# A change to a kernel

A Trainium2 kernel in raw Bass. Each change is traced through the code before it is run; then its result is given, and at the end why.

## The inputs

From the reference program:

~~~python
kernel_name = 'mk_adj_preln_d1_adj_256_d006ec'
_drawn_inputs = setup_inputs
def setup_inputs(seed: int = 0):
    np.random.seed(seed)
    _w = jnp.asarray
    def _rec_inputs():
        import jax
        import jax.numpy as jnp
        _gk = jax.random.key(seed)
        x = -0.000929 + 1 * jax.random.normal(jax.random.fold_in(_gk, 1), (8192, 256), jnp.float32)
        _a = jax.random.bernoulli(jax.random.fold_in(_gk, 2), 0.00390625, (8192, 8192))
        _a = jnp.logical_or(_a, jnp.swapaxes(_a, -1, -2))
        _a = jnp.logical_or(_a, jnp.eye(8192, dtype=bool))
        _af = _a.astype(jnp.float32)
        _af = _af * jax.random.uniform(jax.random.fold_in(_gk, 3), (8192, 8192), jnp.float32, 0.05, 1)
        adj = _af
        return x, adj
    x, adj = _rec_inputs()
    def _L0_gnn_setup():
        import jax, jax.numpy as jnp
        import numpy as np
        N = 4096
        IN = 256
        H = 8
        D = 32
        ALPHA = 0.2
        key = jax.random.key(seed)
        ks = jax.random.split(key, 9)
        xav = lambda k, sh: jax.random.normal(k, sh, jnp.float32) * np.float32(np.sqrt(2.0 / (sh[0] + sh[-1])))
        return {'x': jax.random.normal(ks[0], (N, IN), jnp.float32), 'adj_matrix': jax.random.uniform(ks[1], (N, N), jnp.float32), 'W': xav(ks[2], (H * D, IN)), 'We': xav(ks[3], (H, 1)), 'be': jnp.zeros((H,), jnp.float32), 'a_src': xav(ks[4], (H, D)), 'a_dst': xav(ks[5], (H, D)), 'Wr': xav(ks[6], (H * D, IN)), 'br': jnp.zeros((H * D,), jnp.float32)}
    _L0_gnn_all = _L0_gnn_setup()
    _L0_gnn_in = {k: v for k, v in _L0_gnn_all.items() if k in ('W', 'We', 'be', 'a_src', 'a_dst', 'Wr', 'br', )}
    del _L0_gnn_all
    return {
        "x": x,
        "adj": adj,
        "L0_gnn_W": _L0_gnn_in["W"],
        "L0_gnn_We": _L0_gnn_in["We"],
        "L0_gnn_be": _L0_gnn_in["be"],
        "L0_gnn_a_src": _L0_gnn_in["a_src"],
        "L0_gnn_a_dst": _L0_gnn_in["a_dst"],
        "L0_gnn_Wr": _L0_gnn_in["Wr"],
        "L0_gnn_br": _L0_gnn_in["br"],
    }
def setup_inputs(seed=0):
    import zlib
    import numpy as np
    out = dict(_drawn_inputs(seed))
    spreads = {'L0_gnn_be': (0.0, 0.8), 'L0_gnn_br': (0.0, 0.1)}
    factors = {'L0_gnn_We': 4.996, 'L0_gnn_a_src': 3.188}
    for name, (base, spread) in spreads.items():
        noise = np.random.default_rng([zlib.crc32(name.encode()), seed]).standard_normal(out[name].shape)
        drawn = base * np.exp(spread * noise) if base else spread * noise
        out[name] = jnp.asarray(drawn.astype(out[name].dtype))
    for name, factor in factors.items():
        out[name] = (out[name] * factor).astype(out[name].dtype)
    return out
~~~

## The kernel

This version passes the check below. Parts that the changes do not touch are left out, as marked.

~~~python
import concourse.bass as bass
from concourse import mybir
from contextlib import ExitStack
F32 = mybir.dt.float32
BF16 = mybir.dt.bfloat16
I32 = mybir.dt.int32
ALU = mybir.AluOpType
ACT = mybir.ActivationFunctionType
AX = mybir.AxisListType
RMAX = bass.bass_isa.ReduceOp.max
P = 128
N, C = 8192, 256
H, D = 8, 32
CK = C // P
SLOPE = 0.2
RATIO = SLOPE / (1.0 - SLOPE)
EPS = 1e-5
T = N // P
XL = 8
IB = 1024
NIB = N // IB
NI = IB // P
JT = 2
JC = JT * P
NQ = N // JC
SLOTS = 4
RAW = 2
HALVES = 4 * JT
PR = 8
U = H
HW = D + 3
HX = H * HW + H
BIG = 2.0 ** 100
TINY = 2.0 ** -70
LO, HI = 1e-30, 1e18
T_TOP, T_DEEP = 20.0, 80.0
HB = IB // 512
G = P // D
def gat_layer(nc, x, adj, W, We, be, a_src, a_dst, Wr, br, out):
    ctx = ExitStack()
    with ctx:
        def sb(name, shape, dt=F32):
            return ctx.enter_context(nc.sbuf_tensor(name, shape, dt))
        def sem(name):
            return ctx.enter_context(nc.semaphore(name))
        table_dram = nc.dram_tensor("table_dram", [N, HX], F32).ap()
        plain_dram = nc.dram_tensor("plain_dram", [N, C], F32).ap()
        resid_dram = nc.dram_tensor("resid_dram", [N, C], F32).ap()
        ssrc_dram = nc.dram_tensor("ssrc_dram", [H, N], F32).ap()
        raw = sb("raw", [P, RAW, NI, JC])
        pen = sb("pen", [P, NI, JC], BF16)
        adjT = sb("adjT", [P, 2, 2, JT, IB])
        ps = sb("ps", [P, PR, JT, IB])
        srow = sb("srow", [P, H, IB])
        table = sb("table", [P, SLOTS, JT, HX])
        resid = sb("resid", [P, NI, C])
        result = sb("result", [P, NI, C])
        sums = sb("sums", [P, H // G + 1, IB])
        rsum = sb("rsum", [P, NI * H])
        worst = sb("worst", [P, 1])
# ... lines 61 to 64 left out
        inlo = sb("inlo", [P, NI * H])
        inrange = sb("inrange", [P, NI * H])
        fine = sb("fine", [P, NI * H])
# ... lines 68 to 71 left out
        w_mag = sb("w_mag", [P, H])
        w_scale = sb("w_scale", [P, H])
        w_over = sb("w_over", [P, H])
        w_neg = sb("w_neg", [P, H], I32)
        be_all = sb("be_all", [P, H])
        tmax = sb("tmax", [P, H])
        smin = sb("smin", [P, H])
        tmin = sb("tmin", [P, H])
        ends = sb("ends", [P, 3 * H])
        ends_all = sb("ends_all", [P, 3 * H])
        slope_t = sb("slope_t", [P, H])
        low = sb("low", [P, H])
        high = sb("high", [P, H])
        shift = sb("shift", [P, H])
        rowmax = ps[:, 0:H // JT, :, :].rearrange("p s j i -> p (s j) i")
        top = ps[:, H // JT:2 * H // JT, :, :].rearrange("p s j i -> p (s j) i")
# ... lines 88 to 92 left out
        def part(n):
            used[0] += n
            assert used[0] <= H * IB
            return pool[:, used[0] - n:used[0]]
# ... lines 97 to 115 left out
        tt = part(2 * H).rearrange("p (s h) -> p s h", s=2)
        et = part(2 * H).rearrange("p (s h) -> p s h", s=2)
        tab = part(2 * HX).rearrange("p (s n) -> p s n", s=2)
        hp = part(2 * (C + 2 * H)).rearrange("p (s c) -> p s c", s=2)
        rs = part(2 * C).rearrange("p (s c) -> p s c", s=2)
        ssT = part(2 * P).rearrange("p (s c) -> p s c", s=2)
        banks = [ctx.enter_context(nc.psum_tensor(f"bank{i}", [P, 512], F32)) for i in range(8)]
        NUM = [banks[0:HB], banks[HB:2 * HB]]
        DEN = banks[2 * HB:3 * HB]
        TB = banks[6:8]
# ... lines 126 to 150 left out
        et_ready = sem("et_ready")
# ... lines 152 to 158 left out
        shift_step = sem("shift_step")
# ... lines 160 to 164 left out
        tb_filled = sem("tb_filled")
        kept = sem("kept")
        srow_here = [sem(f"srow_here{h}") for h in range(H)]
        resid_here = sem("resid_here")
        max_ready = sem("max_ready")
        sum_ready = sem("sum_ready")
        p_ready = sem("p_ready")
        p_free = sem("p_free")
        sums_kept = sem("sums_kept")
        sums_turned = sem("sums_turned")
        rsum_ready = sem("rsum_ready")
        scaled = sem("scaled")
        result_ready = sem("result_ready")
# ... lines 178 to 197 left out
        LAST = NIB * NQ + 1
        def exact_count(ib, sweep, jq):
            return ib * (2 * NQ) + sweep * NQ + jq
        def if_again(eng, exact_pass):
            eng.wait_ge(flag_ready, 1)
            flag = eng.value_load(again_flag[0:1, 0:1], min_val=0, max_val=1)
            with eng.If(flag == 1):
                exact_pass()
        block = ctx.enter_context(nc.Block())
        @block.sync
        def _(sp):
            sp.dma_start(wsb[:, 0], W.rearrange("(o p) k -> p o k", p=P)).then_inc(w_here, 16)
            sp.dma_start(wsb[:, 1], Wr.rearrange("(o p) k -> p o k", p=P)).then_inc(w_here, 16)
            sp.dma_start(acol[:, :, 0], a_dst.rearrange("(o g) d -> (g d) o", o=CK),
                         allow_slow_non_contiguous=True).then_inc(small_here, 16)
            sp.dma_start(acol[:, :, 1], a_src.rearrange("(o g) d -> (g d) o", o=CK),
                         allow_slow_non_contiguous=True).then_inc(small_here, 16)
            sp.dma_start(w_all[:, :], We.rearrange("h a -> a h").partition_broadcast(P)).then_inc(small_here, 16)
            sp.dma_start(w_col[0:H, :], We).then_inc(small_here, 16)
# ... lines 217 to 233 left out
            def load_adj(ib, jq, q, s):
                sp.wait_ge(tb_filled, (q + 1) * HALVES)
                sp.dma_start(raw[:, s % RAW], adj[bass.ds(ib * IB, IB), bass.ds(jq * JC, JC)]
                             .rearrange("(n p) j -> p n j", p=P)).then_inc(adj_here[s % RAW], 16)
            def load_table(jq, q, s):
                sp.wait_ge(step_free, q + 1)
                sp.dma_start(table[:, s], table_dram[bass.ds(jq * JC, JC), :]
                             .rearrange("(n p) c -> p n c", p=P)).then_inc(table_here[s], 16)
# ... lines 242 to 268 left out
        def _(gp):
# ... lines 270 to 291 left out
            gp.wait_ge(smax_ready, 1)
            gp.partition_all_reduce(ends_all[:, :], ends[:, :], P, RMAX).then_inc(smax_spread, 1)
            gp.wait_ge(again_ready, 1)
            gp.partition_all_reduce(again_all[:, :], again[:, :], P, RMAX).then_inc(again_spread, 1)
            def exact_pass():
                gp.wait_ge(fast_done, 1)
                with gp.Fori(0, NIB) as ib:
                    gp.wait_ge(rowmax_ready, ib + 1)
                    gp.sem_inc(rowmax_spread, 1)
                    for h in range(H):
                        gp.partition_all_reduce(top[:, h, :], rowmax[:, h, :], P, RMAX).then_inc(rowmax_spread, 1)
            if_again(gp, exact_pass)
        @block.scalar
        def _(act):
            act.sem_inc(hp_stored, 32)
            act.wait_ge(wT_done, 1)
            for k in range(CK):
                nc.scalar.activation(wall[:, k, 0:C], flip[0][:, k * C:(k + 1) * C], ACT.Copy)
                nc.scalar.activation(wall[:, k, C + 2 * H:], flip[1][:, k * C:(k + 1) * C], ACT.Copy)
                nc.scalar.activation(wall[:, k, C:C + 2 * H], projA[0][:, k * 2 * H:(k + 1) * 2 * H],
                                     ACT.Copy).then_inc(wT_kept, 1)
            act.wait_ge(rstd_done, 1)
            nc.scalar.activation(rstd[:, :], nmr[:, :], ACT.Sqrt).then_inc(rstd_done, 1)
            act.wait_ge(norm_ready, 1)
            def normal(t, k):
                act.wait_ge(xn_free, t + 1)
                act.wait_ge(norm_ready, 1)
                if isinstance(t, int):
                    row, r, m = xs[:, t, :], rstd[:, t:t + 1], nmr[:, t:t + 1]
                else:
                    row = xs[:, bass.ds(t, 1), :].rearrange("p a c -> p (a c)")
                    r, m = rstd[:, bass.ds(t, 1)], nmr[:, bass.ds(t, 1)]
                nc.scalar.activation(xn[:, k, :], row, ACT.Relu, bias=m, scale=r).then_inc(xn_ready, 1)
            def keep_h(t, k):
                act.wait_ge(proj_read, t + 1)
                act.wait_ge(proj_done, t + 1)
                act.wait_ge(hp_stored, 16 * t + 16)
                nc.scalar.activation(hp[:, k, :], projA[k][:, 0:C + 2 * H], ACT.Copy).then_inc(hp_ready, 1)
            def flipped(t, k):
                act.wait_ge(proj_read, t + 1)
                act.wait_ge(flip_done, t + 1)
                nc.scalar.activation(hnT[:, k], flip[k][:, 0:C].rearrange("p (k i) -> p k i", k=CK),
                                     ACT.Copy).then_inc(hnT_ready, 1)
            def factor(t, k):
                act.wait_ge(t_ready, t + 1)
                nc.scalar.activation(et[:, k, :], tt[:, k, :], ACT.Exp).then_inc(et_ready, 1)
            normal(0, 0)
            normal(1, 1)
            flipped(0, 0)
            with act.Fori(0, T // 2 - 1) as it:
                for k in range(2):
                    normal(it * 2 + k + 2, k)
# ... lines 344 to 354 left out
            act.wait_ge(xb_ready, T)
            def load_srow(ib, h):
                act.dma_start(srow[:, h:h + 1, :], ssrc_dram[h:h + 1, bass.ds(ib * IB, IB)].partition_broadcast(P))\
                   .then_inc(srow_here[h], 16)
            def load_resid(ib):
                act.dma_start(resid[:, :, :], resid_dram[bass.ds(ib * IB, IB), :]
                              .rearrange("(n p) c -> p n c", p=P)).then_inc(resid_here, 16)
            def store_result(ib, before=0):
                act.wait_ge(result_ready, ib + (before + 1))
                act.dma_start(out[bass.ds(ib * IB, IB), :].rearrange("(n p) c -> p n c", p=P),
                              result[:, :, :]).then_inc(out_done, 16)
            for h in range(H):
                load_srow(0, h)
            load_resid(0)
            act.wait_ge(shift_ready, 1)
            def keep(q, a, n):
                sign, j, half = n // (2 * JT), n // 2 % JT, n % 2
                act.wait_ge(tb_filled, q * HALVES + n + 1 + RAW * HALVES)
                nc.scalar.activation(adjT[:, a, sign, j, half * 512:half * 512 + 512], TB[n % 2][:, :],
                                     ACT.Copy).then_inc(kept, 1)
            def exp(q, h):
                act.wait_ge(sum_ready, q * U + h + 1)
                nc.scalar.activation(ps[:, h], ps[:, h], ACT.Exp, bias=shift[:, h:h + 1],
                                     scale=w_scale[:, h:h + 1]).then_inc(p_ready, 1)
            def keep_sums(ib):
                act.wait_ge(p_free, (ib + 1) * (NQ * U) + PR)
                for n, bank in enumerate(NUM[0] + NUM[1] + DEN):
                    ins = nc.scalar.activation(sums[:, n // HB, n % HB * 512:(n % HB + 1) * 512], bank[:, :],
                                               ACT.Copy)
                ins.then_inc(sums_kept, 1)
            def group(ib, it, end=False, before=None):
                for s in range(SLOTS):
                    q = ib * NQ + it * SLOTS + s
                    for h in range(H):
                        exp(q, h)
                        if before is not None and s == 0 and h == 0:
                            keep_sums(before)
                        if end and s == SLOTS - 1:
                            load_srow((ib + 1) % NIB, h)
                        for n in range(2 * h, min(2 * h + 2, HALVES)):
                            keep(q + 1, (s + 1) % 2, n)
            last = NQ // SLOTS - 1
            for n in range(HALVES):
                keep(0, 0, n)
            group(0, 0)
# ... lines 400 to 411 left out
            def exact_pass():
                act.wait_ge(fast_done, 1)
                with act.Fori(0, NIB) as ib:
# ... lines 415 to 420 left out
                    with act.Fori(0, NQ) as jq:
                        for n in range(HALVES):
                            keep(exact_count(ib, 1, jq) + LAST, 0, n)
                        for h in range(H):
                            for j in range(JT):
                                act.wait_ge(edge_ready, (ib * NQ + jq) * (U * JT) + h * JT + j + 1)
                                nc.scalar.activation(edge[:, j, :], edge[:, j, :], ACT.Exp,
                                                     scale=w_mag[:, h:h + 1]).then_inc(edge_p, 1)
                    keep_sums(ib + NIB)
                    load_resid(ib)
# ... lines 431 to 433 left out
        def _(dve):
            v = nc.vector
            dve.sem_inc(proj_read, 2)
            dve.sem_inc(scaled, 4 * HB)
            dve.sem_inc(stored, 16)
            dve.sem_inc(out_done, 16)
            v.memset(fine[:, :], 1.0)
            v.memset(tmax[:, :], -3.0e38)
            v.memset(tmin[:, :], 3.0e38)
            v.memset(smin[:, :], 3.0e38).then_inc(smax_step, 1)
            dve.wait_ge(small_here, 16 * 6)
            dve.wait_ge(amat_zero, 1)
            for o in range(CK):
                for g in range(P // D):
                    for m in range(2):
                        h = o * (P // D) + g
                        ins = v.tensor_copy(amat[g * D:(g + 1) * D, o, m * H + h:m * H + h + 1],
                                            acol[g * D:(g + 1) * D, o, m:m + 1])
            ins.then_inc(amat_ready, 1)
            v.tensor_scalar(w_neg[:, :], w_all[:, :], 0.0, None, ALU.is_lt)
            v.scalar_tensor_tensor(w_col_abs[0:H, :], w_col[0:H, :], -1.0, w_col[0:H, :], ALU.mult, ALU.max)
            v.scalar_tensor_tensor(w_abs[:, :], w_all[:, :], -1.0, w_all[:, :], ALU.mult, ALU.max)\
             .then_inc(wsgn_step, 1)
            dve.wait_ge(wsgn_step, 1)
            v.tensor_scalar(w_col_mag[0:H, :], w_col_abs[0:H, :], TINY, None, ALU.max)
            v.tensor_scalar(w_mag[:, :], w_abs[:, :], TINY, None, ALU.max).then_inc(wsgn_step, 1)
            dve.wait_ge(wsgn_step, 2)
            v.tensor_scalar(w_scale[:, :], w_mag[:, :], 1.0 - SLOPE, None, ALU.mult)
            v.reciprocal(w_col_inv[0:H, :], w_col_mag[0:H, :])
            v.reciprocal(w_abs[:, :], w_mag[:, :]).then_inc(wsgn_step, 1)
            dve.wait_ge(wsgn_step, 3)
            v.tensor_scalar(w_col_over[0:H, :], w_col_inv[0:H, :], -1.0, None, ALU.mult)
            v.tensor_scalar(w_over[:, :], w_abs[:, :], -1.0, None, ALU.mult).then_inc(wsgn_step, 1)
            dve.wait_ge(wsgn_step, 4)
            for t in range(T):
# ... lines 469 to 474 left out
            dve.wait_ge(aggr_done, T)
            v.tensor_scalar(nmr[:, :], mv[:, :, 1], EPS, None, ALU.add).then_inc(rstd_done, 1)
            dve.wait_ge(rstd_done, 2)
            v.reciprocal(rstd[:, :], rstd[:, :]).then_inc(rstd_done, 1)
            dve.wait_ge(rstd_done, 3)
            v.scalar_tensor_tensor(nmr[:, :], mv[:, :, 0], -1.0, rstd[:, :], ALU.mult, ALU.mult)\
             .then_inc(norm_ready, 1)
            def rest(t, k):
                dve.wait_ge(hp_ready, t + 1)
                v.tensor_tensor(tt[:, k, :], hp[:, k, C:C + H], be_all[:, :], ALU.add).then_inc(t_ready, 1)
                dve.wait_ge(smax_step, t + 1)
                v.tensor_tensor(smin[:, :], hp[:, k, C + H:C + 2 * H], smin[:, :], ALU.min)
                v.tensor_tensor(tmin[:, :], hp[:, k, C:C + H], tmin[:, :], ALU.min)
                v.tensor_tensor(tmax[:, :], hp[:, k, C:C + H], tmax[:, :], ALU.max).then_inc(smax_step, 1)
                dve.wait_ge(stored, 48 * t + 16)
                v.tensor_scalar(ssT[0:H, k, :], projB[k][0:H, C:C + P], w_col_over[0:H, :], None, ALU.mult)
                dve.wait_ge(xb_ready, t + 1)
                v.tensor_tensor(rs[:, k, :], projB[k][:, 0:C], xb[:, k, :], ALU.add)
                dve.wait_ge(t_ready, t + 1)
                v.tensor_tensor(tab[:, k, H * HW:], tt[:, k, :], w_over[:, :], ALU.mult)
            def heads(t, k):
                dve.wait_ge(et_ready, t + 1)
                rows = tab[:, k, 0:H * HW].rearrange("p (h d) -> p h d", h=H)
                v.tensor_copy(rows[:, :, D + 1], et[:, k, :])
                v.tensor_tensor(rows[:, :, 0:D], hp[:, k, 0:C].rearrange("p (h d) -> p h d", h=H),
                                et[:, k, :].unsqueeze(2).to_broadcast([P, H, D]), ALU.mult).then_inc(tab_ready, 1)
                dve.wait_ge(tab_ready, t + 1)
                dve.sem_inc(proj_read, 1)
# ... lines 503 to 508 left out
                rest(it * 2 + 2, 0)
            heads(T - 2, 0)
            rest(T - 1, 1)
            heads(T - 1, 1)
            dve.wait_ge(smax_step, T + 1)
            v.tensor_scalar(ends[:, H:2 * H], smin[:, :], -1.0, None, ALU.mult)
            v.scalar_tensor_tensor(ends[:, 2 * H:], tmin[:, :], -1.0, be_all[:, :], ALU.mult, ALU.subtract)
            v.tensor_tensor(ends[:, 0:H], tmax[:, :], be_all[:, :], ALU.add).then_inc(smax_ready, 1)
            dve.wait_ge(smax_spread, 1)
            v.tensor_scalar(slope_t[:, :], ends_all[:, 0:H], SLOPE, None, ALU.mult).then_inc(shift_step, 1)
            v.tensor_scalar(inlo[:, 0:H], ends_all[:, 0:H], T_TOP, None, ALU.is_le).then_inc(fine_step, 1)
            dve.wait_ge(fine_step, 1)
            v.scalar_tensor_tensor(fine[:, 0:H], ends_all[:, 2 * H:], T_DEEP, inlo[:, 0:H], ALU.is_le, ALU.mult)\
             .then_inc(range_step, 3)
            dve.wait_ge(shift_step, 1)
            v.scalar_tensor_tensor(low[:, :], ends_all[:, H:2 * H], 1.0 - SLOPE, slope_t[:, :], ALU.mult, ALU.add)\
             .then_inc(shift_step, 1)
            dve.wait_ge(shift_step, 2)
            v.tensor_tensor(high[:, :], low[:, :], ends_all[:, 0:H], ALU.max).then_inc(shift_step, 1)
            dve.wait_ge(shift_step, 3)
            v.tensor_scalar(shift[:, :], high[:, :], -1.0, None, ALU.mult).then_inc(shift_ready, 1)
            which = [v.value_load(w_neg[0:1, h:h + 1], min_val=0, max_val=1) for h in range(H)]
            def penalise(q, s):
                dve.wait_ge(adj_here[s % RAW], q * (16 // RAW) + 16 - (s % RAW) * (16 // RAW))
                if not (isinstance(q, int) and q == 0):
                    dve.wait_ge(tb_filled, q * HALVES + RAW * HALVES)
                v.tensor_scalar(pen[:, :, :], raw[:, s % RAW], 0.0, -BIG, ALU.is_le, ALU.mult).then_inc(pen_ready, 1)
            def signed(s, h):
                return adjT[:, s % 2, bass.ds(which[h], 1)].rearrange("p a j i -> p (a j) i")
            def maximum(q, s, h):
                dve.wait_ge(p_free, q * U + h + 1)
                for j in range(JT):
                    ins = v.scalar_tensor_tensor(
                        ps[:, h, j], srow[:, h, :], table[:, s, j, H * HW + h:H * HW + h + 1],
                        adjT[:, s % 2, bass.ds(which[h], 1), j, :].rearrange("p a i -> p (a i)"), ALU.add, ALU.max)
                ins.then_inc(max_ready, 1)
            def exponent(q, s, h):
                dve.wait_ge(max_ready, q * U + h + 1)
                v.scalar_tensor_tensor(ps[:, h], signed(s, h), RATIO, ps[:, h], ALU.mult, ALU.add)\
                 .then_inc(sum_ready, 1)
            def finish(ib):
                dve.wait_ge(sums_turned, ib + 1)
                dve.wait_ge(range_step, ib * 3 + 3)
                for b in range(HB):
                    n = NI // HB * H
                    den = DEN[b][:, :].rearrange("p (n g x) -> p n x g", n=NI // HB, g=G)[:, :, 0:H // G, :]
                    v.reciprocal(rsum[:, b * n:(b + 1) * n].rearrange("p (n r g) -> p n r g", r=H // G, g=G), den)\
                     .then_inc(rsum_ready, 1)
                dve.wait_ge(out_done, ib * 16 + 16)
                dve.wait_ge(rsum_ready, (ib + 1) * HB)
                for k, bank in enumerate(NUM[0] + NUM[1]):
                    rows = result[:, 2 * k:2 * k + 2, :].rearrange("p n (r g d) -> p (n r) g d", g=G, d=D)
                    acc = bank[:, :].rearrange("p (m g d) -> p m g d", g=G, d=D)
                    over = rsum[:, k * 2 * H:(k + 1) * 2 * H].rearrange("p (m g) -> p m g", g=G)
                    for g in (0, 2):
                        v.tensor_tensor(rows[:, :, g:g + 2, :], acc[:, :, g:g + 2, :],
                                        over[:, :, (g + 2) % G:(g + 2) % G + 2].unsqueeze(3)
                                        .to_broadcast([P, 4, 2, D]), ALU.mult).then_inc(scaled, 1)
                v.tensor_scalar(inlo[:, :], rsum[:, :], HI, None, ALU.is_le).then_inc(range_step, 1)
                dve.wait_ge(range_step, ib * 3 + 4)
                v.scalar_tensor_tensor(inrange[:, :], rsum[:, :], LO, inlo[:, :], ALU.is_ge, ALU.mult)\
                 .then_inc(range_step, 1)
                dve.wait_ge(range_step, ib * 3 + 5)
                v.tensor_tensor(fine[:, :], fine[:, :], inrange[:, :], ALU.mult).then_inc(range_step, 1)
                dve.wait_ge(scaled, (ib + 2) * 4 * HB)
                dve.wait_ge(resid_here, (ib + 1) * 16)
                v.tensor_tensor(result[:, :, :], result[:, :, :], resid[:, :, :], ALU.add).then_inc(result_ready, 1)
            def group(ib, it, start=False, first=False, finishing=None):
                for s in range(SLOTS):
                    q = ib * NQ + it * SLOTS + s
                    dve.wait_ge(table_here[s], q * (16 // SLOTS) + (16 - s * (16 // SLOTS)))
                    for h in range(H):
                        if h == 0:
                            dve.wait_ge(kept, (q + 2) * HALVES)
                        if first and s == 0:
                            dve.wait_ge(srow_here[h], ib * 16 + 16)
                        maximum(q, s, h)
                        if h:
                            exponent(q, s, h - 1)
                        elif not (start and s == 0):
                            exponent(q - 1, s - 1, U - 1)
                        if h == 0:
                            penalise(q + 1, s + 1)
                    if finishing is not None and s == 0:
                        finish(finishing)
            penalise(0, 0)
            group(0, 0, start=True, first=True)
            with dve.Fori(0, NIB - 1) as ib:
                with dve.Fori(1, NQ // SLOTS) as it:
                    group(ib, it)
                group(ib + 1, 0, first=True, finishing=ib)
            with dve.Fori(1, NQ // SLOTS) as it:
                group(NIB - 1, it)
            exponent(NIB * NQ - 1, SLOTS - 1, U - 1)
            finish(NIB - 1)
            dve.wait_ge(range_step, NIB * 3 + 3)
            v.tensor_reduce(worst[:, :], fine[:, :], AX.X, ALU.min).then_inc(fine_step, 1)
            dve.wait_ge(fine_step, 2)
            v.tensor_scalar(again[:, :], worst[:, :], 0.5, None, ALU.is_lt).then_inc(again_ready, 1)
            dve.wait_ge(again_spread, 1)
            v.tensor_copy(again_flag[:, :], again_all[:, :]).then_inc(flag_ready, 1)
            def exact_pass():
                dve.wait_ge(fast_done, 1)
                def mask(n):
                    dve.wait_ge(exact_adj, n * 16 + 16)
                    v.tensor_scalar(pen[:, :, :], raw[:, 0], 0.0, -BIG, ALU.is_le, ALU.mult).then_inc(exact_pen, 1)
                    dve.wait_ge(exact_table, n * 16 + 16)
                    dve.wait_ge(exact_plain, n * 16 + 16)
                    dve.wait_ge(kept, (n + (LAST + 2)) * HALVES)
                def adj_of(h, j):
                    return adjT[:, 0, bass.ds(which[h], 1), j, :].rearrange("p a i -> p (a i)")
                def t_over(h, j):
                    return table[:, 0, j, H * HW + h:H * HW + h + 1]
                with dve.Fori(0, NIB) as ib:
                    dve.wait_ge(result_ready, ib + NIB)
                    v.memset(rowmax[:, :, :], -3.0e38).then_inc(rowmax_step, H)
                    with dve.Fori(0, NQ) as jq:
                        mask(exact_count(ib, 0, jq))
                        for j in range(JT):
                            for h in range(H):
                                dve.wait_ge(rowmax_step, (ib * (NQ * JT + 1) + jq * JT) * H + j * H + h + 1)
                                v.scalar_tensor_tensor(rowmax[:, h, :], adj_of(h, j), t_over(h, j), rowmax[:, h, :],
                                                       ALU.subtract, ALU.max).then_inc(rowmax_step, 1)
                        dve.wait_ge(rowmax_step, (ib * (NQ * JT + 1) + jq * JT) * H + (JT + 1) * H)
                        dve.sem_inc(exact_used, 1)
                    dve.sem_inc(rowmax_ready, 1)
                    for h in range(H):
                        dve.wait_ge(rowmax_spread, ib * (H + 1) + h + 2)
                        dve.wait_ge(srow_here[h], ib * 16 + (NIB + 2) * 16)
                        v.tensor_tensor(rowmax[:, h, :], top[:, h, :], srow[:, h, :], ALU.subtract).then_inc(top_step, 1)
                        dve.wait_ge(top_step, ib * (3 * H + 1) + h * 3 + 1)
                        v.scalar_tensor_tensor(rowmax[:, h, :], rowmax[:, h, :], SLOPE, rowmax[:, h, :],
                                               ALU.mult, ALU.max).then_inc(top_step, 1)
                        dve.wait_ge(top_step, ib * (3 * H + 1) + h * 3 + 2)
                        v.scalar_tensor_tensor(top[:, h, :], top[:, h, :], -BIG / 2, rowmax[:, h, :],
                                               ALU.is_gt, ALU.mult).then_inc(top_step, 1)
                    dve.wait_ge(top_step, ib * (3 * H + 1) + 3 * H)
                    dve.sem_inc(top_step, 1)
# ... lines 647 to 665 left out
        def _(pe):
# ... lines 667 to 686 left out
            def flip_x(t, k):
                pe.wait_ge(xn_ready, t + 1)
                for c in range(CK):
                    ins = nc.tensor.transpose(flip[k][:, c * P:(c + 1) * P], xn[:, k, c * P:(c + 1) * P], eye[:, :])
                ins.then_inc(flip_done, 1)
            def project(t, k):
                pe.wait_ge(hnT_ready, t + 1)
# ... lines 694 to 701 left out
                for c in range(CK):
                    ins = mm(projB[k][0:H, C:C + P], wall[:, c, C + H:C + 2 * H], hnT[:, k, c, :],
                             start=(c == 0), stop=(c == CK - 1))
                ins.then_inc(proj_done, 1)
            flip_x(0, 0)
            with pe.Fori(0, T // 2 - 1) as it:
# ... lines 708 to 713 left out
            def flip_half(q, s, n):
                sign, j, half = n // (2 * JT), n // 2 % JT, n % 2
                pe.wait_ge(kept, q * HALVES + n + 7)
                bank = TB[n % 2]
                for c in range(4):
                    at = slice(c * P, (c + 1) * P)
                    mm(bank[:, at], pen[:, half * 4 + c, j * P:(j + 1) * P], eye_bf[:, :],
                       start=True, stop=False, skip_group_check=True)
                    ins = mm(bank[:, at], raw[:, s % RAW, half * 4 + c, j * P:(j + 1) * P],
                             (minus_eye if sign else eye)[:, :], start=False, stop=True, skip_group_check=True)
                ins.then_inc(tb_filled, 1)
            def clear_sums(ib):
                pe.wait_ge(scaled, (ib + 1) * 4 * HB)
                for bank in NUM[0] + NUM[1] + DEN:
                    mm(bank[:, :], zeros[:, 0:P], zeros[:, :], start=True, stop=False, skip_group_check=True)
            def turn_sums(ib):
                pe.wait_ge(sums_kept, ib + 1)
                for n in range(NI):
                    bank = (NUM[0] + NUM[1])[n // 2]
                    for r in range(H // G):
                        nc.tensor.transpose(bank[:, n % 2 * C + r * P:n % 2 * C + (r + 1) * P],
                                            sums[:, r, n * P:(n + 1) * P], eye[:, :])
                    b = n // (NI // HB)
                    ins = nc.tensor.transpose(DEN[b][:, n % (NI // HB) * P:(n % (NI // HB) + 1) * P],
                                              sums[:, H // G, n * P:(n + 1) * P], eye[:, :])
                ins.then_inc(sums_turned, 1)
            pe.wait_ge(tab_ready, T)
            pe.wait_ge(pen_ready, 1)
            for n in range(HALVES):
                flip_half(0, 0, n)
            with pe.Fori(0, NIB) as ib:
                clear_sums(ib)
                with pe.Fori(0, NQ // SLOTS) as it:
                    for s in range(SLOTS):
                        q = ib * NQ + it * SLOTS + s
                        for h in range(H):
                            if h == 0:
                                pe.wait_ge(pen_ready, q + 2)
                            for n in range(2 * h, min(2 * h + 2, HALVES)):
                                flip_half(q + 1, s + 1, n)
                            if h % 2:
                                pe.wait_ge(p_ready, q * U + h + 1)
                                for j in range(JT):
                                    for b in range(HB):
                                        at = slice(b * 512, (b + 1) * 512)
                                        for m in (h - 1, h):
                                            g = m % G * D
                                            mm(NUM[m // G][b][g:g + D, :], table[:, s, j, m * HW:m * HW + D],
                                               ps[:, m, j, at], start=False, stop=False, skip_group_check=True)
                                        for m in (h - 1, h):
                                            g = (m + 2) % G * D
                                            c = m * HW + D + (1 - m // G)
                                            ins = mm(DEN[b][g:g + 2, :], table[:, s, j, c:c + 2],
                                                     ps[:, m, j, at], start=False, stop=False, skip_group_check=True)
                                ins.then_inc(p_free, 2)
                            if h == 1:
                                pe.wait_ge(p_free, q * U + PR)
                                pe.sem_inc(step_free, 1)
                turn_sums(ib)
            def exact_pass():
                pe.wait_ge(fast_done, 1)
                pe.sem_inc(edge_free, JT)
                with pe.Fori(0, NIB) as ib:
# ... lines 777 to 781 left out
                    with pe.Fori(0, NQ) as jq:
# ... lines 783 to 785 left out
                        for m in range(H):
                            for j in range(JT):
                                pe.wait_ge(edge_p, (ib * NQ + jq) * (U * JT) + m * JT + j + 1)
                                for b in range(HB):
                                    at = slice(b * 512, (b + 1) * 512)
# ... lines 791 to 795 left out
                                    ins = mm(DEN[b][g:g + 2, :], unit_col[:, c:c + 2],
                                             edge[:, j, at], start=False, stop=False, skip_group_check=True)
                                ins.then_inc(edge_free, 1)
                            pe.wait_ge(edge_free, (ib * NQ + jq) * (U * JT) + m * JT + 2 * JT)
                            pe.sem_inc(p_free, 1)
                    turn_sums(ib + NIB)
            if_again(pe, exact_pass)
_INS = ['x', 'adj', 'L0_gnn_W', 'L0_gnn_We', 'L0_gnn_be', 'L0_gnn_a_src', 'L0_gnn_a_dst', 'L0_gnn_Wr', 'L0_gnn_br']
_OUTS = [((N, C), 'float32')]
def kernel(**inputs):
# ... lines 806 to 811 left out
    for name in _INS:
        a = _np.ascontiguousarray(inputs[name])
        arrays[f"in_{name}_dram"] = a
        args.append(nc.dram_tensor(f"in_{name}_dram", a.shape, _mybir.dt.from_np(a.dtype), kind="ExternalInput").ap())
    for i, (shape, dtype) in enumerate(_OUTS):
        dt = _mybir.dt.from_np(_np.dtype(dtype))
        args.append(nc.dram_tensor(f"out_{i}_dram", shape, dt, kind="ExternalOutput").ap())
# ... lines 819 to 822 left out
~~~

## The check

Each version is built for the chip and then run in the instruction-level simulator with its race detector on. The run must end, and the outputs must be finite and agree with the reference within bounds. A version can fail by a data race, a semaphore race, a deadlock, NaN or inf, wrong values, a read of memory that it has not written, or a refusal by the build. The simulator fills memory that was never written with NaN and refuses most reads of bytes that still belong to an earlier tile.

## Change 1, to the kernel above

~~~diff
--- before.py
+++ after.py
@@ -27,7 +27,10 @@
 RAW = 2
 HALVES = 4 * JT
 PR = 8
+FINISH_AT = 3
 U = H
+SPLIT = 2
+HS = H - SPLIT
 HW = D + 3
 HX = H * HW + H
 BIG = 2.0 ** 100
@@ -51,6 +54,7 @@
         pen = sb("pen", [P, NI, JC], BF16)
         adjT = sb("adjT", [P, 2, 2, JT, IB])
         ps = sb("ps", [P, PR, JT, IB])
+        low_part = sb("low_part", [P, SPLIT, JT, IB])
         srow = sb("srow", [P, H, IB])
         table = sb("table", [P, SLOTS, JT, HX])
         resid = sb("resid", [P, NI, C])
@@ -76,9 +80,14 @@
         be_all = sb("be_all", [P, H])
         tmax = sb("tmax", [P, H])
         smin = sb("smin", [P, H])
+        smax = sb("smax", [P, SPLIT])
+        w_minus = sb("w_minus", [P, SPLIT])
+        top_x = sb("top_x", [P, SPLIT])
+        one_over = sb("one_over", [P, SPLIT])
+        minus_one = sb("minus_one", [P, SPLIT])
         tmin = sb("tmin", [P, H])
-        ends = sb("ends", [P, 3 * H])
-        ends_all = sb("ends_all", [P, 3 * H])
+        ends = sb("ends", [P, 3 * H + SPLIT])
+        ends_all = sb("ends_all", [P, 3 * H + SPLIT])
         slope_t = sb("slope_t", [P, H])
         low = sb("low", [P, H])
         high = sb("high", [P, H])
@@ -168,6 +177,8 @@
         resid_here = sem("resid_here")
         max_ready = sem("max_ready")
         sum_ready = sem("sum_ready")
+        split_step = sem("split_step")
+        one_step = sem("one_step")
         p_ready = sem("p_ready")
         p_free = sem("p_free")
         sums_kept = sem("sums_kept")
@@ -334,7 +345,7 @@
                                      ACT.Copy).then_inc(hnT_ready, 1)
             def factor(t, k):
                 act.wait_ge(t_ready, t + 1)
-                nc.scalar.activation(et[:, k, :], tt[:, k, :], ACT.Exp).then_inc(et_ready, 1)
+                nc.scalar.activation(et[:, k, 0:HS], tt[:, k, 0:HS], ACT.Exp).then_inc(et_ready, 1)
             normal(0, 0)
             normal(1, 1)
             flipped(0, 0)
@@ -367,6 +378,10 @@
                 load_srow(0, h)
             load_resid(0)
             act.wait_ge(shift_ready, 1)
+            nc.scalar.activation(one_over[:, :], shift[:, HS:], ACT.Exp).then_inc(one_step, 1)
+            act.wait_ge(one_step, 1)
+            nc.scalar.activation(minus_one[:, :], one_over[:, :], ACT.Copy, scale=-1.0).then_inc(one_step, 1)
+            act.wait_ge(one_step, 2)
             def keep(q, a, n):
                 sign, j, half = n // (2 * JT), n // 2 % JT, n % 2
                 act.wait_ge(tb_filled, q * HALVES + n + 1 + RAW * HALVES)
@@ -376,6 +391,23 @@
                 act.wait_ge(sum_ready, q * U + h + 1)
                 nc.scalar.activation(ps[:, h], ps[:, h], ACT.Exp, bias=shift[:, h:h + 1],
                                      scale=w_scale[:, h:h + 1]).then_inc(p_ready, 1)
+            def split(q):
+                heads = range(HS, H)
+                for h in heads:
+                    act.wait_ge(sum_ready, q * U + h + 1)
+                    nc.scalar.activation(low_part[:, h - HS], ps[:, h], ACT.Relu,
+                                         scale=w_minus[:, h - HS:h - HS + 1]).then_inc(split_step, 1)
+                for h in heads:
+                    act.wait_ge(split_step, q * (2 * SPLIT) + (h - HS + 1))
+                    nc.scalar.activation(ps[:, h], ps[:, h], ACT.Exp, bias=shift[:, h:h + 1],
+                                         scale=w_mag[:, h:h + 1]).then_inc(split_step, 1)
+                for h in heads:
+                    nc.scalar.activation(low_part[:, h - HS], low_part[:, h - HS], ACT.Exp, bias=shift[:, h:h + 1],
+                                         scale=-SLOPE)
+                for h in heads:
+                    act.wait_ge(split_step, q * (2 * SPLIT) + (h - HS + 1 + SPLIT))
+                    nc.scalar.activation(ps[:, h], ps[:, h], ACT.Relu, bias=minus_one[:, h - HS:h - HS + 1])\
+                     .then_inc(p_ready, 1)
             def keep_sums(ib):
                 act.wait_ge(p_free, (ib + 1) * (NQ * U) + PR)
                 for n, bank in enumerate(NUM[0] + NUM[1] + DEN):
@@ -386,7 +418,10 @@
                 for s in range(SLOTS):
                     q = ib * NQ + it * SLOTS + s
                     for h in range(H):
-                        exp(q, h)
+                        if h < HS:
+                            exp(q, h)
+                        elif h == H - 1:
+                            split(q)
                         if before is not None and s == 0 and h == 0:
                             keep_sums(before)
                         if end and s == SLOTS - 1:
@@ -440,6 +475,8 @@
             v.memset(fine[:, :], 1.0)
             v.memset(tmax[:, :], -3.0e38)
             v.memset(tmin[:, :], 3.0e38)
+            v.memset(smax[:, :], -3.0e38)
+            v.memset(et[:, :, HS:], 1.0)
             v.memset(smin[:, :], 3.0e38).then_inc(smax_step, 1)
             dve.wait_ge(small_here, 16 * 6)
             dve.wait_ge(amat_zero, 1)
@@ -458,6 +495,7 @@
             v.tensor_scalar(w_col_mag[0:H, :], w_col_abs[0:H, :], TINY, None, ALU.max)
             v.tensor_scalar(w_mag[:, :], w_abs[:, :], TINY, None, ALU.max).then_inc(wsgn_step, 1)
             dve.wait_ge(wsgn_step, 2)
+            v.tensor_scalar(w_minus[:, :], w_mag[:, HS:], -1.0, None, ALU.mult)
             v.tensor_scalar(w_scale[:, :], w_mag[:, :], 1.0 - SLOPE, None, ALU.mult)
             v.reciprocal(w_col_inv[0:H, :], w_col_mag[0:H, :])
             v.reciprocal(w_abs[:, :], w_mag[:, :]).then_inc(wsgn_step, 1)
@@ -484,6 +522,7 @@
                 v.tensor_tensor(tt[:, k, :], hp[:, k, C:C + H], be_all[:, :], ALU.add).then_inc(t_ready, 1)
                 dve.wait_ge(smax_step, t + 1)
                 v.tensor_tensor(smin[:, :], hp[:, k, C + H:C + 2 * H], smin[:, :], ALU.min)
+                v.tensor_tensor(smax[:, :], hp[:, k, C + H + HS:C + 2 * H], smax[:, :], ALU.max)
                 v.tensor_tensor(tmin[:, :], hp[:, k, C:C + H], tmin[:, :], ALU.min)
                 v.tensor_tensor(tmax[:, :], hp[:, k, C:C + H], tmax[:, :], ALU.max).then_inc(smax_step, 1)
                 dve.wait_ge(stored, 48 * t + 16)
@@ -512,13 +551,14 @@
             heads(T - 1, 1)
             dve.wait_ge(smax_step, T + 1)
             v.tensor_scalar(ends[:, H:2 * H], smin[:, :], -1.0, None, ALU.mult)
-            v.scalar_tensor_tensor(ends[:, 2 * H:], tmin[:, :], -1.0, be_all[:, :], ALU.mult, ALU.subtract)
+            v.tensor_copy(ends[:, 3 * H:], smax[:, :])
+            v.scalar_tensor_tensor(ends[:, 2 * H:3 * H], tmin[:, :], -1.0, be_all[:, :], ALU.mult, ALU.subtract)
             v.tensor_tensor(ends[:, 0:H], tmax[:, :], be_all[:, :], ALU.add).then_inc(smax_ready, 1)
             dve.wait_ge(smax_spread, 1)
             v.tensor_scalar(slope_t[:, :], ends_all[:, 0:H], SLOPE, None, ALU.mult).then_inc(shift_step, 1)
             v.tensor_scalar(inlo[:, 0:H], ends_all[:, 0:H], T_TOP, None, ALU.is_le).then_inc(fine_step, 1)
             dve.wait_ge(fine_step, 1)
-            v.scalar_tensor_tensor(fine[:, 0:H], ends_all[:, 2 * H:], T_DEEP, inlo[:, 0:H], ALU.is_le, ALU.mult)\
+            v.scalar_tensor_tensor(fine[:, 0:H], ends_all[:, 2 * H:3 * H], T_DEEP, inlo[:, 0:H], ALU.is_le, ALU.mult)\
              .then_inc(range_step, 3)
             dve.wait_ge(shift_step, 1)
             v.scalar_tensor_tensor(low[:, :], ends_all[:, H:2 * H], 1.0 - SLOPE, slope_t[:, :], ALU.mult, ALU.add)\
@@ -526,6 +566,11 @@
             dve.wait_ge(shift_step, 2)
             v.tensor_tensor(high[:, :], low[:, :], ends_all[:, 0:H], ALU.max).then_inc(shift_step, 1)
             dve.wait_ge(shift_step, 3)
+            v.tensor_tensor(top_x[:, :], ends_all[:, HS:H], ends_all[:, 3 * H:], ALU.add).then_inc(shift_step, 1)
+            dve.wait_ge(shift_step, 4)
+            v.scalar_tensor_tensor(high[:, HS:], top_x[:, :], SLOPE, top_x[:, :], ALU.mult, ALU.max)\
+             .then_inc(shift_step, 1)
+            dve.wait_ge(shift_step, 5)
             v.tensor_scalar(shift[:, :], high[:, :], -1.0, None, ALU.mult).then_inc(shift_ready, 1)
             which = [v.value_load(w_neg[0:1, h:h + 1], min_val=0, max_val=1) for h in range(H)]
             def penalise(q, s):
@@ -543,9 +588,16 @@
                         adjT[:, s % 2, bass.ds(which[h], 1), j, :].rearrange("p a i -> p (a i)"), ALU.add, ALU.max)
                 ins.then_inc(max_ready, 1)
             def exponent(q, s, h):
-                dve.wait_ge(max_ready, q * U + h + 1)
+                dve.wait_ge(max_ready, q * HS + h + 1)
                 v.scalar_tensor_tensor(ps[:, h], signed(s, h), RATIO, ps[:, h], ALU.mult, ALU.add)\
                  .then_inc(sum_ready, 1)
+            def edges(q, s, h):
+                dve.wait_ge(p_free, q * U + h + 1)
+                for j in range(JT):
+                    ins = v.scalar_tensor_tensor(
+                        ps[:, h, j], adjT[:, s % 2, bass.ds(which[h], 1), j, :].rearrange("p a i -> p (a i)"),
+                        table[:, s, j, H * HW + h:H * HW + h + 1], srow[:, h, :], ALU.subtract, ALU.subtract)
+                ins.then_inc(sum_ready, 1)
             def finish(ib):
                 dve.wait_ge(sums_turned, ib + 1)
                 dve.wait_ge(range_step, ib * 3 + 3)
@@ -573,7 +625,7 @@
                 dve.wait_ge(scaled, (ib + 2) * 4 * HB)
                 dve.wait_ge(resid_here, (ib + 1) * 16)
                 v.tensor_tensor(result[:, :, :], result[:, :, :], resid[:, :, :], ALU.add).then_inc(result_ready, 1)
-            def group(ib, it, start=False, first=False, finishing=None):
+            def group(ib, it, first=False, finishing=None):
                 for s in range(SLOTS):
                     q = ib * NQ + it * SLOTS + s
                     dve.wait_ge(table_here[s], q * (16 // SLOTS) + (16 - s * (16 // SLOTS)))
@@ -582,24 +634,24 @@
                             dve.wait_ge(kept, (q + 2) * HALVES)
                         if first and s == 0:
                             dve.wait_ge(srow_here[h], ib * 16 + 16)
-                        maximum(q, s, h)
-                        if h:
+                        if h < HS:
+                            maximum(q, s, h)
+                        if 0 < h <= HS:
                             exponent(q, s, h - 1)
-                        elif not (start and s == 0):
-                            exponent(q - 1, s - 1, U - 1)
+                        if h >= HS:
+                            edges(q, s, h)
                         if h == 0:
                             penalise(q + 1, s + 1)
-                    if finishing is not None and s == 0:
-                        finish(finishing)
+                        if finishing is not None and s == 0 and h == FINISH_AT:
+                            finish(finishing)
             penalise(0, 0)
-            group(0, 0, start=True, first=True)
+            group(0, 0, first=True)
             with dve.Fori(0, NIB - 1) as ib:
                 with dve.Fori(1, NQ // SLOTS) as it:
                     group(ib, it)
                 group(ib + 1, 0, first=True, finishing=ib)
             with dve.Fori(1, NQ // SLOTS) as it:
                 group(NIB - 1, it)
-            exponent(NIB * NQ - 1, SLOTS - 1, U - 1)
             finish(NIB - 1)
             dve.wait_ge(range_step, NIB * 3 + 3)
             v.tensor_reduce(worst[:, :], fine[:, :], AX.X, ALU.min).then_inc(fine_step, 1)
@@ -726,6 +778,20 @@
                 pe.wait_ge(scaled, (ib + 1) * 4 * HB)
                 for bank in NUM[0] + NUM[1] + DEN:
                     mm(bank[:, :], zeros[:, 0:P], zeros[:, :], start=True, stop=False, skip_group_check=True)
+            def add_pair(s, h, weights):
+                for j in range(JT):
+                    for b in range(HB):
+                        at = slice(b * 512, (b + 1) * 512)
+                        for m in (h - 1, h):
+                            g = m % G * D
+                            mm(NUM[m // G][b][g:g + D, :], table[:, s, j, m * HW:m * HW + D],
+                               weights[:, m - (h - 1), j, at], start=False, stop=False, skip_group_check=True)
+                        for m in (h - 1, h):
+                            g = (m + 2) % G * D
+                            c = m * HW + D + (1 - m // G)
+                            ins = mm(DEN[b][g:g + 2, :], table[:, s, j, c:c + 2],
+                                     weights[:, m - (h - 1), j, at], start=False, stop=False, skip_group_check=True)
+                return ins
             def turn_sums(ib):
                 pe.wait_ge(sums_kept, ib + 1)
                 for n in range(NI):
@@ -753,18 +819,9 @@
                                 flip_half(q + 1, s + 1, n)
                             if h % 2:
                                 pe.wait_ge(p_ready, q * U + h + 1)
-                                for j in range(JT):
-                                    for b in range(HB):
-                                        at = slice(b * 512, (b + 1) * 512)
-                                        for m in (h - 1, h):
-                                            g = m % G * D
-                                            mm(NUM[m // G][b][g:g + D, :], table[:, s, j, m * HW:m * HW + D],
-                                               ps[:, m, j, at], start=False, stop=False, skip_group_check=True)
-                                        for m in (h - 1, h):
-                                            g = (m + 2) % G * D
-                                            c = m * HW + D + (1 - m // G)
-                                            ins = mm(DEN[b][g:g + 2, :], table[:, s, j, c:c + 2],
-                                                     ps[:, m, j, at], start=False, stop=False, skip_group_check=True)
+                                ins = add_pair(s, h, ps[:, h - 1:h + 1])
+                                if h >= HS:
+                                    ins = add_pair(s, h, low_part[:, h - 1 - HS:h + 1 - HS])
                                 ins.then_inc(p_free, 2)
                             if h == 1:
                                 pe.wait_ge(p_free, q * U + PR)
~~~

### Trace

**Step 1. The diff, hunk by hunk.**
- Constants: `FINISH_AT = 3`, `SPLIT = 2`, `HS = 6`.
- New SBUF: `low_part` [P,2,2,1024] (16 KiB), `smax`, `w_minus`, `top_x`, `one_over`, `minus_one`. `ends` and `ends_all` grow to 26 columns.
- New semaphores: `split_step`, `one_step`.
- ACT: `factor` writes only `et[..., 0:HS]`. `one_over` and `minus_one` are computed from `shift`. A new `split(q)` runs for heads 6 and 7. In `group`, `exp` runs for h<6, nothing at h=6, and `split` at h=7.
- DVE start: memsets of `smax` and `et[:, :, HS:]`, plus `w_minus`. `rest` updates `smax`, `ends` takes it, and `high[:, HS:]` is rewritten through `top_x`.
- DVE loop: `exponent` waits `max_ready` at 6 per step, `edges` is new, `finish` moves to h==3, and the carried-over exponent of head 7 is gone.
- PE: `add_pair` runs on `ps`, and again on `low_part` for h=7.

**Step 2. Space.** Large tensors per partition: raw 16384, pen 4096, adjT 32768, ps 65536, srow 32768, table 9216, resid 8192, result 8192, sums 12288, together 189440. With `low_part` this is 205824, against about 208 KiB. That leaves about 7000 bytes for the small tensors, some of whose declarations are left out. The total cannot be formed, so no refusal can be claimed.

**Step 3. The arithmetic of heads 6 and 7.** `srow` holds -s/|w|, and the table's last columns hold -(t+be)/|w|. `edges` computes (adjT - t_over) - srow = x/|w|, or about -2^100 where masked.
- `low_part` = Relu(-|w|·x/|w|) = relu(-x), then Exp with scale -0.2 gives exp(0.2x+shift) for x<0 and exp(shift) for x>=0.
- `ps` = exp(x+shift) - exp(shift), clipped at 0.
- The sum is exp(leaky(x)+shift) on both sides, and 0 where masked.
- The factor exp(t) must then be 1, and `v.memset(et[:, :, HS:], 1.0)` supplies it. It is ordered before `heads` by the later increment on `smax_step` and the wait in `rest(0)`.
- `shift` for these heads is the negative of leaky(max t + max s), which suits x. Values hold.

**Step 4. Setup chain.** `shift_step` goes 3 (`high`), 4 (`top_x`), 5 (`high[:, HS:]`), each followed by its wait. `smax` is updated after `smax_step >= t+1`, and the previous trip's `tmax` increment comes after that trip's `smax` write. `w_minus` follows `wsgn_step` 2 and reaches ACT through `shift_ready`. `one_over` is waited on by `one_step` 1 and `minus_one` by 2. All are ordered.

**Step 5. Counts per step q.** `sum_ready`: exponents 0..4 at h=1..5, exponent 5 then edges 6 at h=6, edges 7 at h=7. That is 8 in head order, matching `q * U + h + 1`. `max_ready` is 6 per step, matching `q * HS + h + 1`. `p_ready` gets 6 from `exp` and 2 from `split`. `split_step` gets 4: for q=0 the waits are 1, 2, 3, 4, and for q=5 they are 21..24. `p_free` is 2 per pair, 8 per step.

**Step 6. Is `low_part` reused too early?** Its first write waits `sum_ready >= q*8+7`, which follows `edges(q, .., 6)`. That waited `p_free >= q*8+7`, so all four pairs of q-1, and the last pair's increment sits on the `low_part` matmul. PE reads `low_part` after `p_ready` q*8+8, raised by an ACT instruction behind both low Exps on a FIFO queue. Within `split`, both Relus are waited on before the Exps overwrite their data, and the Exps before the final Relus.

**Step 7. adjT reuse.** `keep(q+1, ...)` overwrites the slot of q-1 after `exp(q, 0)`, hence after `sum_ready >= q*8+1`. All of q-1's edges reads came earlier on DVE. Ordered.

**Step 8. `finish` at h==3.** It needs `sums_turned`, hence `keep_sums` after `exp(q,0)`, hence exponent(q,0) at DVE's h=1. This comes before h==3. `maximum` for h<=3 needs only the last step's pairs. PE sits in `clear_sums` on `scaled`, which `finish` gives. ACT's following `keep(q+1)` waits for PE's flips, but DVE asks nothing of those before `finish`. No cycle is seen. The position of `store_result` is left out.

**Step 9. srow reuse: what orders `load_srow` after its last reader?** On ACT:
`if h < HS: exp(q, h)`, `elif h == H - 1: split(q)`, then `if end and s == SLOTS - 1: load_srow((ib + 1) % NIB, h)`.

Before the change each `load_srow(.., h)` followed `exp(q, h)`, whose `sum_ready >= q*U+h+1` implied that `maximum(q, s, h)` had read `srow[:, h]`. Now, for the last step of block 0, q = 31 (NQ = 32, s = 3):
- h=5: ACT waits `sum_ready >= 31*8+6 = 254`, runs the Exp and issues the load of srow 5. `maximum(31,3,5)` has finished by then.
- h=6: neither branch is taken. There is no `before`, and the `keep` range is `range(12, 8)`, empty. The DMA into `srow[:, 6:7, :]` is issued with nothing newer than 254 behind it.
- h=7: `split` waits 255 and 256, then srow 7 is loaded. That one is ordered.

On DVE, `exponent(31,3,5)` raises `sum_ready` to 254, and only then comes `edges(31,3,6)`, which reads `srow[:, h, :]` for j=0 and j=1 and raises 255.

**Step 10. Does another wait close it?** `load_srow` holds only `act.dma_start(...)` with an increment on `srow_here[h]`. The engine's queue order does not help either: the reader is on DVE, and the DMA is not held by ACT's data work. The DVE wait on `srow_here[6]` guards only the next block's first read. So the write of the next block's row 6 and the `edges` read of this block's row 6 have no order. The read takes two 1024-element instructions, about 2 µs, beginning as 254 is raised, and the load is issued in the same period. The call with `end=True` is in left-out lines, but the row must be reloaded each block through this parameter, and the printed body fixes the order.

**Step 11. Remaining places.** The table slot is freed at PE's h==1 after `p_free >= q*8+8`, which implies that `edges` of q-1 has read it. New ACT operands are SBUF fp32 [P,1] scalars. The new DVE `edges` has SBUF inputs starting at partition 0. Both are legal. `exact_pass` is partly left out.

**Step 12. Weighing.** Counts, arithmetic and `low_part` hold. The one fault is the unguarded reload of `srow[:, 6]` at the end of each row block, because the removed `exp(q, 6)` carried its wait. It is unordered on every schedule, so a race detector should report it before any value comparison. Wrong values are the weaker alternative; space is a small residual risk. The forecast is a data race.

Verdict before the run: it fails with a data race (chance of passing: 5 in 100).

### Result

The version failed with a data race.

~~~text
RaceCondition: Single-core race (core 0)
WRITE(srow) without proper synchronization with prior op READ(srow) which is DVE instruction #1551, but this WRITE is only synchronized with DVE instructions through #1549. The current op is SDMA packets on HWDGE queue of Activation (qActDynamicHW) engines 0,1,2,3,4,5,6,7,8,9,10,11,12,13,14,15 (#15 on engine 0).
Prior Instruction I-3833 : DVE TensorScalarPtr out=[dt.float32@ps_set+13312:[[16384, 128], [1, 1024]]] in=[dt.float32@adjT_set:R[DVE_tmp_3392][[8192, 128], [1, 1024]], dt.float32@table_set+2302:[[2304, 128], [1, 1]], dt.float32@srow_set+6144:[[8192, 128], [1, 1024]]] op0=AluOpType.subtract reverse0=False op1=AluOpType.subtract reverse1=False apply_transpose=False is_tensor_scalar_addr=False is_scalar_tensor_tensor=True is_tensor_tensor_scan=False negate_second_output=False  update:S[sum_ready]++1
Current Instruction I-1461 : ACT DMACopy out=[dt.float32@srow_set+6144:[[8192, 128], [1, 1024]], R64[Activation_bcreg0_lo:Activation_bcreg0_hi]] in=[dt.float32@ssrc_dram_set:R[Activation_tmp_1459][[0, 128], [1, 1024]], R64[Activation_bcreg0_lo:Activation_bcreg0_hi]] queue=qActDynamicHW mode=Copy oob_is_err=True cce_op=AluOpType.bypass single_packet=False ant_dge_precooked=True  update:S[srow_here6]+=16
~~~

## Trying a fix

Step 9 found it: DVE #1551, I-3833, is the second `edges` read of row 6, at `srow_set+6144`; ACT's DMA I-1461 overwrites that row, synchronized only through #1549. The repair must make the load wait for `sum_ready` at `q * U + h + 1`, at the load itself.

~~~diff
--- before.py
+++ after.py
@@ -426,4 +426,5 @@
                             keep_sums(before)
                         if end and s == SLOTS - 1:
+                            act.wait_ge(sum_ready, q * U + h + 1)
                             load_srow((ib + 1) % NIB, h)
                         for n in range(2 * h, min(2 * h + 2, HALVES)):
~~~

At h=6 the load now waits for 255, which the second `edges` instruction raises; the other rows repeat a wait already made. No new cycle shows: `edges` for head 6 needs only the pairs of step q-1, whose `split` ACT has finished. No count and no space changes. What remains is a fault that the race hid, later in the row-block change or in left-out lines, so a pass is likely. Chance of passing: 85 in 100.

The patched version passed the check.

The run confirms that the added wait removes the reported race and leaves none that the check finds; the patched version was not run on a chip. It cures the fault: the DMA for row 6 now follows both `edges` reads. Rows 0 to 5 and 7 repeat a wait already made. No printed work is given up, since `split(q)` waits for the same count next. The wait need not stand at the load itself, as was said before the run: a load of row 6 issued after `split(q)` would be covered by the counts that `split(q)` waits for. The printed lines show no other place to mend.

## Why change 1 failed

The deciding rule, that a write must be synchronized with the buffer's earlier reader, comes from the message. The Trainium skill's architecture overview says that engines synchronize only through semaphores, so the race is open on a chip too: head 6 may read the next block's row (not run).

Before the change, `exp(q, 6)` stood ahead of the load, and its wait for q·8+7 also protected the reload.

The trace in hindsight. Step 9 decided it, and step 10 rightly found no other wait. Recounted: the 205824 and about 7000 bytes of step 2, the 8 `sum_ready` and 4 `split_step` increments of step 5, and the `p_free` bounds of steps 6 and 11, which rest on a starting count that is left out; the wait in `keep_sums` points to `PR`.

Steps 9 and 10 leaned on an `end=True` call in left-out lines; the message confirms that the reload is there. Step 8 left the place of `store_result` open and step 2 the space total. The patched version's pass settles both for the check.

To carry over. When a change moves, merges or removes work that carried a wait, list each write issued after it that relied on that wait, and check that the order that remains puts each write after its buffer's last reader.
